# A change to a kernel

A Trainium2 kernel in raw Bass. Each change is traced through the code before it is run; then its result is given, and at the end why.

## The inputs

From the reference program:

~~~python
kernel_name = 'mk_adaln_d1_jaxref_r4_e3b618'
_drawn_inputs = setup_inputs
def setup_inputs(seed: int=0):
    np.random.seed(seed)
    _w = jnp.asarray
    def _L0_attn_setup():
        import jax, jax.numpy as jnp
        import numpy as np
        import math
        HIDDEN = 256
        key = jax.random.key(seed)
        kx, kq, kk, kv = jax.random.split(key, 4)
        B, S, H = (4, 1024, HIDDEN)
        scale = 1.0 / math.sqrt(H)
        x = jax.random.normal(kx, (B, S, H), dtype=jnp.float32)
        Wq = jax.random.normal(kq, (H, H), dtype=jnp.float32) * scale
        Wk = jax.random.normal(kk, (H, H), dtype=jnp.float32) * scale
        Wv = jax.random.normal(kv, (H, H), dtype=jnp.float32) * scale
        return {'x': x, 'Wq': Wq, 'Wk': Wk, 'Wv': Wv}
    _L0_attn_in = _L0_attn_setup()
    def _L0_ffn_setup():
        import jax, jax.numpy as jnp
        import numpy as np
        from jax import lax
        D = 256
        E = 8
        F = 1024
        TOP_K = 2
        key = jax.random.key(seed)
        ks = jax.random.split(key, 8)
        s = 0.02
        return {'x': jax.random.normal(ks[0], (4, 512, D), dtype=jnp.float32), 'gate_w': jax.random.normal(ks[1], (D, E), dtype=jnp.float32) * s, 'gate_b': jnp.zeros((E,), dtype=jnp.float32), 'w1': jax.random.normal(ks[2], (E, D, F), dtype=jnp.float32) * s, 'b1': jnp.zeros((E, F), dtype=jnp.float32), 'w2': jax.random.normal(ks[3], (E, F, D), dtype=jnp.float32) * s, 'b2': jnp.zeros((E, D), dtype=jnp.float32)}
    _L0_ffn_in = _L0_ffn_setup()
    _L0_c = _w((lambda *s: np.random.randn(*s).astype(np.float32) * 0.05)(8, 256))
    _L0_wmod = _w((lambda *s: np.random.randn(*s).astype(np.float32) * 0.05)(256, 6 * 256) * 256 ** (-0.5))
    _d = {'L0_attn_x': _L0_attn_in['x'], 'L0_attn_Wq': _L0_attn_in['Wq'], 'L0_attn_Wk': _L0_attn_in['Wk'], 'L0_attn_Wv': _L0_attn_in['Wv'], 'L0_ffn_gate_w': _L0_ffn_in['gate_w'], 'L0_ffn_gate_b': _L0_ffn_in['gate_b'], 'L0_ffn_w1': _L0_ffn_in['w1'], 'L0_ffn_b1': _L0_ffn_in['b1'], 'L0_ffn_w2': _L0_ffn_in['w2'], 'L0_ffn_b2': _L0_ffn_in['b2'], 'L0_c': _L0_c, 'L0_wmod': _L0_wmod}
    _x0 = _d['L0_attn_x']
    _d['L0_attn_x'] = jax.random.normal(jax.random.fold_in(jax.random.key(seed), 1), (8, 512, 256), dtype=_x0.dtype)
    del _x0
    return _d
def setup_inputs(seed=0):
    import zlib
    import numpy as np
    out = dict(_drawn_inputs(seed))
    spreads = {'L0_ffn_gate_b': (0.0, 0.49), 'L0_ffn_b1': (0.0, 0.8), 'L0_ffn_b2': (0.0, 0.45)}
    factors = {'L0_ffn_w1': 2.913, 'L0_ffn_w2': 2.717}
    for name, (base, spread) in spreads.items():
        noise = np.random.default_rng([zlib.crc32(name.encode()), seed]).standard_normal(out[name].shape)
        drawn = base * np.exp(spread * noise) if base else spread * noise
        out[name] = jnp.asarray(drawn.astype(out[name].dtype))
    for name, factor in factors.items():
        out[name] = (out[name] * factor).astype(out[name].dtype)
    return out
~~~

## The kernel

This version passes the check below. Parts that the changes do not touch are left out, as marked.

~~~python
from contextlib import ExitStack
import concourse.bass as bass
from concourse import mybir
from concourse.alu_op_type import AluOpType as ALU
F32 = mybir.dt.float32
F32R = mybir.dt.float32r
BF16 = mybir.dt.bfloat16
I32 = mybir.dt.int32
U32 = mybir.dt.uint32
ACT = mybir.ActivationFunctionType
AX = mybir.AxisListType
P = 128
B, S, D = 8, 512, 256
NB = S // P
KD = D // P
E, F = 8, 1024
KF = F // P
NT = B * S
TT = 256
TB = TT // P
CAP = NT + TT
TILES = 2 * NT // TT + E
GB, RW, ID, ROW = D, 2 * D, 2 * D + E, 2 * D + 2 * E
AUX = ROW - D
FAR = 1 << 20
EPS = 1e-5
MASKED = -3.0e38
LAG = 4
class Batch:
    def __init__(self, val, half, pair):
        self.val, self.half, self.pair = val, half, pair
    def next(self):
        return Batch(self.val + 1, 1 - self.half, self.pair + self.half)
    def prev(self):
        return Batch(self.val - 1, 1 - self.half, self.pair - (1 - self.half))
def wait(eng, sem, count):
    if isinstance(count, int) and count <= 0:
        return
    eng.wait_ge(sem, count)
class Chain:
    def __init__(self, eng, sem, per, times):
        self.eng, self.sem, self.per, self.base, self.n = eng, sem, per, times * per, 0
    def step(self, ins):
        self.n += 1
        assert self.n <= self.per
        ins.then_inc(self.sem, 1)
    def done(self):
        self.eng.wait_ge(self.sem, self.base + self.n)
def over_batches(eng, iteration):
    first = Batch(0, 0, 0)
    iteration(None, first, None, None)
    iteration(first, first.next(), first, None)
    with eng.Fori(0, (B - 4) // 2) as m:
        for k in (Batch(2 * m + 1, 1, m), Batch(2 * m + 2, 0, m + 1)):
            iteration(k, k.next(), k, k.prev())
    for n in range(B - 3, B + 1):
        k = Batch(n, n % 2, n // 2)
        iteration(k, k.next() if n + 1 < B else None, k if n < B else None, k.prev())
def there(b, more=0):
    return b is not None and not (isinstance(b.val, int) and b.val + more >= B)
def over_experts(eng, expert):
    with eng.Fori(0, (E - 2) // 2) as m:
        expert(2 * m, 0, 2)
        expert(2 * m + 1, 1, 2)
    expert(E - 2, 0, 1)
    expert(E - 1, 1, 0)
def layer(nc, x, Wq, Wk, Wv, gate_w, gate_b, w1, b1, w2, b2, c, wmod, out):
    ctx = ExitStack()
    with ctx:
        def sb(name, shape, dt=F32, where=ctx):
            return where.enter_context(nc.sbuf_tensor(name, shape, dt))
        def sem(name):
            return ctx.enter_context(nc.semaphore(name))
        lists = nc.dram_tensor("lists", [E * CAP, ROW], F32).ap()
        modd = nc.dram_tensor("modd", [B, 6 * D], F32).ap()
# ... lines 76 to 113 left out
        gbias = s1("gbias", [P, NB, E])
# ... lines 115 to 151 left out
        rows = s1("rows", [P, 2 * NB, ROW])
# ... lines 153 to 161 left out
        before = s1("before", [P, NB + 1, E], BF16)
# ... lines 163 to 187 left out
        ps = ctx.enter_context(nc.psum_tensor("ps", [P, 8, 512], F32))
        BANK_T, BANK_QA, BANK_QB, BANK_S, BANK_P, BANK_O = 0, 2, 3, 4, 6, 7
        BANK_H, BANK_Y, BANK_X, BANK_YT = 0, 4, 6, 7
        w_in = sem("w_in")
# ... lines 192 to 195 left out
        setup_dve = sem("setup_dve")
        mod_out = sem("mod_out")
        xa_in = [sem(f"xa_in{n}") for n in range(2)]
        xr_in = [sem(f"xr_in{n}") for n in range(2)]
        mb_in = [sem(f"mb_in{n}") for n in range(2)]
        gb_in = [sem(f"gb_in{n}") for n in range(2)]
        x1_out = [sem(f"x1_out{n}") for n in range(2)]
        scattered = [sem(f"scattered{n}") for n in range(2)]
        mt_ready = sem("mt_ready")
        l1a, l1b, l2a, l2b = sem("l1a"), sem("l1b"), sem("l2a"), sem("l2b")
        l1_act, l2_act = sem("l1_act"), sem("l2_act")
        xn_ready = sem("xn_ready")
        t_done = sem("t_done")
        h_full = sem("h_full")
        h_hi, h_lo = sem("h_hi"), sem("h_lo")
        q_done, q_hi, q_lo = sem("q_done"), sem("q_hi"), sem("q_lo")
        v_done, v_hi, v_lo = sem("v_done"), sem("v_hi"), sem("v_lo")
        s_done, neg_max, p_exp = sem("s_done"), sem("neg_max"), sem("p_exp")
        pt_done, pt_hi, pt_lo = sem("pt_done"), sem("pt_hi"), sem("pt_lo")
        o_done, r_inv, o_scaled = sem("o_done"), sem("r_inv"), sem("o_scaled")
        x1_ready = sem("x1_ready")
        h2_mid, h2_ready = sem("h2_mid"), sem("h2_ready")
        gt_done, g_full = sem("gt_done"), sem("g_full")
        lg_done, lg_read = sem("lg_done"), sem("lg_read")
        ra_s, rb_s, rc_s = sem("ra_s"), sem("rb_s"), sem("rc_s")
        el_done = sem("el_done")
        ps_done, ps_read = sem("ps_done"), sem("ps_read")
        cnt_done, tab_s = sem("cnt_done"), sem("tab_s")
        passed = sem("passed")
        over = sem("over")
        pad_out = sem("pad_out")
        st_in = sem("st_in")
        w_hi, w_lo = sem("w_hi"), sem("w_lo")
        b_cur, w_cur = sem("b_cur"), sem("w_cur")
        xt_in, aux_in = sem("xt_in"), sem("aux_in")
        x_done = sem("x_done")
        x_hi, x_lo = sem("x_hi"), sem("x_lo")
        m1_done, g_act, g_hi, g_lo = sem("m1_done"), sem("g_act"), sem("g_hi"), sem("g_lo")
        m2_done, y_act, yt_done, y_sc = sem("m2_done"), sem("y_act"), sem("yt_done"), sem("y_sc")
        added = sem("added")
        clear = sem("clear")
        L1A, L1B, L2A, L2B, RA, RB, RC = 9, 3, 9, 3, 18, 6, 5
        N_TAB = 10
        block = ctx.enter_context(nc.Block())
        def phase_over(eng):
            eng.wait_ge(over, 4)
        def tile_range(eng, e):
            def load(col, low, high):
                at = tab[0:1, col:col + 1] if isinstance(col, int) else tab[0:1, bass.ds(col, 1)]
                return eng.value_load(at, min_val=low, max_val=high)
            return load(e + 0, 0, TILES - 1), load(e + 1, 1, TILES), load(e + 9, 0, E * CAP)
        def wait_alone(eng, *waits):
            for sm, n in waits:
                wait(eng, sm, n)
            eng.sem_inc(passed, 1)
        @block.sync
        def _(sp):
# ... lines 253 to 260 left out
                (rows80[E * KF:E * (KF + KD), :], b2.rearrange("e (j p) -> (e j) p", p=P)),
            ):
                sp.dma_start(dst, src).then_inc(w_in, 16)
            for i in range(NB):
                sp.dma_start(gbias[:, i, :], gate_b.partition_broadcast(P)) \
                  .then_inc(w_in, 16)
            def at(ap, v):
                return ap[bass.ds(v, 1)]
            def load_xa(b):
                sp.dma_start(xa[b.half][:, :, :], at(xb, b.val).rearrange("a p i d -> p (a i) d")) \
                  .then_inc(xa_in[b.half], 16)
            def load_stage(e):
                sp.dma_start(stage1[:, :, :], at(w1, e).rearrange("a (j p) f -> p (a j) f", p=P)).then_inc(st_in, 16)
                sp.dma_start(stage2[:, :, :], at(w2, e).rearrange("a (j p) d -> p (a j) d", p=P)).then_inc(st_in, 16)
            first = Batch(0, 0, 0)
            load_xa(first)
            load_xa(first.next())
            sp.wait_ge(setup_dve, SETUP_MODS)
            sp.dma_start(modd, mods[:, :, :].rearrange("b m d -> b (m d)")).then_inc(mod_out, 16)
            load_stage(0)
            sp.wait_ge(mod_out, 16)
            def load_batch(b):
                sp.dma_start(xr[b.half][:, :, :], at(xb, b.val).rearrange("a p i d -> p (a i) d")) \
                  .then_inc(xr_in[b.half], 16)
                sp.dma_start(mb[b.half][:, :, :].rearrange("p m d -> p (m d)"),
                             at(modd, b.val)[:, 2 * D:5 * D].rearrange("a d -> (a d)").partition_broadcast(P)).then_inc(mb_in[b.half], 16)
            def load_gb(b):
                sp.dma_start(rows[:, b.half * NB:(b.half + 1) * NB, GB:GB + D],
                             at(modd, b.val)[:, 5 * D:6 * D].rearrange("a d -> (a d)").partition_broadcast(P)
                             .unsqueeze(1).to_broadcast([P, NB, D])).then_inc(gb_in[b.half], 16)
            def iteration(k, a, b, g):
                if k is None:
                    load_batch(a)
                    sp.wait_ge(xn_ready, NB)
                    load_xa(a.next().next())
                    return
                if b is not None:
                    wait(sp, scattered[b.half], 16 * 2 * NB * b.pair)
                    load_gb(b)
                if there(k, 3):
                    wait(sp, xn_ready, NB * (k.val + 2))
                    load_xa(k.next().next().next())
                if a is not None:
                    if g is not None:
                        wait(sp, h2_ready, NB * (g.val + 1))
                        wait(sp, x1_out[g.half], 16 * (g.pair + 1))
                    load_batch(a)
                if b is not None:
                    wait(sp, x1_ready, NB * (b.val + 1))
                    sp.dma_start(at(outb, b.val).rearrange("a p i d -> p (a i) d"), xr[b.half][:, :, :]) \
                      .then_inc(x1_out[b.half], 16)
            over_batches(sp, iteration)
            sp.wait_ge(w_lo, 2)
            load_stage(1)
            phase_over(sp)
            for half in range(2):
                sp.wait_ge(x1_out[half], 16 * (B // 2))
                sp.wait_ge(scattered[half], 16 * 2 * NB * (B // 2))
            with sp.Fori(0, E) as e:
                end = sp.value_load(tab[0:1, bass.ds(e + 17, 1)], min_val=0, max_val=E * CAP - TT)
                sp.dma_start(lists[bass.ds(end, TT), :].rearrange("(s p) c -> p s c", p=P), pad[:, :, :]) \
                  .then_inc(pad_out, 16)
            sp.wait_ge(pad_out, 16 * E)
            def load_xt(row):
                sp.dma_start(xt[:, :, :], lists[bass.ds(row, TT), 0:D].rearrange("(s p) d -> p s d", p=P)) \
                  .then_inc(xt_in, 16)
            def expert(e, half, later):
                lo, hi, base = tile_range(sp, e)
                with sp.Fori(lo, hi) as g:
                    row = nc.s_assert_within(sp.snap(g * TT + base), 0, E * CAP - TT,
                                             skip_runtime_bounds_check_because="a list's tiles lie within it")
                    sp.wait_ge(x_done, g)
                    load_xt(row)
                if later == 2:
                    sp.wait_ge(w_lo, 2 * e + 4)
                    load_stage(e + 2)
            over_experts(sp, expert)
            total = sp.value_load(tab[0:1, E:E + 1], min_val=E, max_val=TILES)
            sp.wait_ge(x_done, total)
            load_xt(0)
        @block.gpsimd
        def _(pool):
            pool.memset(ident[:, :], 0.0).then_inc(consts, 1)
            pool.memset(maskb[:, :], 0.0).then_inc(consts, 1)
            pool.memset(identb[:, :], 0.0).then_inc(consts, 1)
            pool.memset(trib[:, :], 0.0).then_inc(consts, 1)
# ... lines 347 to 378 left out
            def hT_rest(b):
                wait(pool, h_hi, b.val + 1)
                wait(pool, s_done, NB * (b.val - 1))
                pool.tensor_tensor(hl[b.half][:, :, :], hf[:, :, :], hh[b.half][:, :, :].bitcast(F32),
                                   ALU.subtract).then_inc(h_lo, 1)
            def residual(b, i):
                wait(pool, o_scaled, NB * b.val + i + 1)
                if i == 0:
                    wait(pool, xr_in[b.half], 16 * (b.pair + 1))
                pool.tensor_tensor(xr[b.half][:, i, :], xr[b.half][:, i, :], ob[:, i, :], ALU.add) \
                    .then_inc(x1_ready, 1)
            def scatter(b):
                wait_alone(pool, (rc_s, RC * (b.val + 1)), (rb_s, RB * (b.val + 1)),
                           (h2_ready, NB * (b.val + 1)), (gb_in[b.half], 16 * (b.pair + 1)))
                for i in range(NB):
                    for pick in range(2):
                        pool.indirect_dma_start(
                            lists, bass.IndirectOffsetOnAxis(ap=slots[b.half][:, pick, i:i + 1], axis=0),
                            rows[:, b.half * NB + i, :], None).then_inc(scattered[b.half], 16)
            def iteration(k, a, b, g):
                if k is None:
                    normalise(a)
                    hT_rest(a)
                    normalise(a.next())
                    split_rest(0, 0)
                    return
                if a is not None:
                    hT_rest(a)
                for i in range(NB):
                    if b is not None:
                        residual(b, i)
                    if i == 1 and there(a, 1):
                        normalise(a.next())
                if g is not None:
                    scatter(g)
            over_batches(pool, iteration)
            for half in range(2):
                pool.wait_ge(scattered[half], 16 * 2 * NB * (B // 2))
            pool.engine_nop().then_inc(over, 1)
            phase_over(pool)
            pool.wait_ge(clear, 5)
            pool.wait_ge(pad_out, 16 * E)
            for half in range(2):
                pool.wait_ge(x1_out[half], 16 * (B // 2))
            def add_rows(g):
                wait_alone(pool, (y_sc, 2 * g + 2))
                for s in range(TB):
                    pool.indirect_dma_start(
                        out_rows, bass.IndirectOffsetOnAxis(ap=aux_i[:, s, ID - D:ID - D + 1], axis=0),
                        ysc[:, s, :], None, compute_op=ALU.add, bounds_check=NT - 1, oob_is_err=False) \
                        .then_inc(added, 16)
                wait_alone(pool, (added, 32 * g + 32))
            def expert(e, half, later):
                lo, hi, base = tile_range(pool, e)
                if later:
                    pool.wait_ge(m2_done, lo)
                    split_rest(e + 1, 1 - half)
                with pool.Fori(lo, hi) as g:
                    row = nc.s_assert_within(pool.snap(g * TT + base), 0, E * CAP - TT,
                                             skip_runtime_bounds_check_because="a list's tiles lie within it")
                    add_rows(g)
                    pool.dma_start(aux[:, :, :], lists[bass.ds(row, TT), D:ROW]
                                   .rearrange("(s p) d -> p s d", p=P)).then_inc(aux_in, 16)
            over_experts(pool, expert)
            total = pool.value_load(tab[0:1, E:E + 1], min_val=E, max_val=TILES)
            add_rows(total)
        @block.scalar
        def _(act):
            act.preload_act_table_set("natural_log_exp_and_others")
            act.wait_ge(setup_dve, 1)
            act.activation(ecT[:, :, :], cT[:, :, :], ACT.Exp, scale=-1.0).then_inc(setup_act, 1)
            def seed(b, sem_in, per, buf, sem_out):
                wait(act, sem_in, per * (b.val + 1))
# ... lines 452 to 491 left out
            def iteration(k, a, b, g):
                if k is None:
                    seed(a, l1a, L1A, ln1, l1_act)
                    hT(a)
                    for m in range(KD):
                        queries_hi(a, m)
                    for p in range(2):
                        values_hi(a, p)
                    seed(a.next(), l1a, L1A, ln1, l1_act)
                    return
                if g is not None:
                    seed(g, l2a, L2A, ln2, l2_act)
                if a is not None:
                    hT(a)
                if b is not None:
                    exps(b, 0)
                    exps(b, 1)
                    probs_hi(b, 0)
                    exps(b, 2)
                    probs_hi(b, 1)
                if a is not None:
                    queries_hi(a, 0)
                    queries_hi(a, 1)
                    if there(a, 1):
                        seed(a.next(), l1a, L1A, ln1, l1_act)
                if g is not None:
                    h2T(g)
                if b is not None:
                    exps(b, 3)
                    probs_hi(b, 2)
                if a is not None:
                    values_hi(a, 0)
                    values_hi(a, 1)
                if b is not None:
                    probs_hi(b, 3)
                if g is not None:
                    exp_gap(g)
            over_batches(act, iteration)
            act.preload_act_table_set("gelu_and_others")
            act.wait_ge(el_done, B)
            act.sem_inc(over, 1)
            phase_over(act)
            def tokens_hi(n):
                act.wait_ge(x_done, n)
                act.activation(xth[:, :, :], ps[:, BANK_X, :].rearrange("p (j t) -> p j t", j=KD), ACT.Copy) \
                   .then_inc(x_hi, 1)
            tokens_hi(1)
            def expert(e, half, later):
                lo, hi, base = tile_range(act, e)
                wait(act, b_cur, e + 1)
                with act.Fori(lo, hi) as g:
                    for j in range(KF):
                        act.wait_ge(m1_done, KF * g + j + 1)
                        act.activation(gf[:, j, :], ps[:, BANK_H + j % 4, 0:TT], ACT.Gelu,
                                       bias=bcur[half][:, j:j + 1]).then_inc(g_act, 1)
                    tokens_hi(g + 2)
                    act.wait_ge(m2_done, g + 1)
                    act.wait_ge(yt_done, g + 1)
                    for j in range(KD):
                        act.activation(yT[:, j, :], ps[:, BANK_Y + j, 0:TT], ACT.Identity,
                                       bias=bcur[half][:, KF + j:KF + j + 1]).then_inc(y_act, 1)
            over_experts(act, expert)
        @block.vector
        def _(dve):
            ch = Chain(dve, setup_dve, 64, 0)
            dve.wait_ge(consts, 9)
            dve.wait_ge(setup_pe, 1)
            ch.step(dve.tensor_copy(cT[:, :, :], ps[:, 0, 0:KD * B].rearrange("p (j b) -> p j b", j=KD)))
# ... lines 560 to 597 left out
            ch.done()
            assert ch.n == SETUP_ALL, ch.n
            dve.wait_ge(iotas, 7)
            def prepare(e, half):
                dve.tensor_scalar(bcur[half][:, 0:KF], biasT[:, bass.ds(e * KF, KF)], 0.0, None, ALU.add)
                dve.tensor_scalar(bcur[half][:, KF:KF + KD], biasT[:, bass.ds(e * KD + E * KF, KD)], 0.0, None,
                                  ALU.add).then_inc(b_cur, 1)
                wait(dve, st_in, 32 * (e + 1))
                dve.tensor_copy(w1h[half][:, :, :], stage1[:, :, :]).then_inc(w_hi, 1)
                dve.tensor_copy(w2h[half][:, :, :], stage2[:, :, :]).then_inc(w_hi, 1)
            def spread(b, xin, st, mv, ln, chain):
                for i in range(NB):
                    chain.step(dve.bn_stats(st[:, i, :], xin[b.half][:, i, :]))
                wait_alone(dve, (chain.sem, chain.base + chain.n))
                for i in range(NB):
                    chain.step(dve.bn_aggr(mv[:, i, :], st[:, i, :]))
                chain.done()
                chain.step(dve.tensor_scalar(ln[:, 0, :], mv[:, :, 1], EPS, None, ALU.add))
# ... lines 616 to 620 left out
                chain.step(dve.scalar_tensor_tensor(r[:, :], ln[:, 3, :], 1.5, ln[:, 2, :], ALU.add, ALU.mult))
            def norm1_a(b):
                wait(dve, xn_ready, NB * b.val)
                wait(dve, xa_in[b.half], 16 * (b.pair + 1))
                spread(b, xa, st1, mv1, ln1, Chain(dve, l1a, L1A, b.val))
            def norm1_b(b):
                wait(dve, l1_act, 2 * b.val + 2)
                refine(ln1, r1, Chain(dve, l1b, L1B, b.val))
            def mod_columns(b):
# ... lines 630 to 649 left out
            def probs_lo(b, i):
                wait(dve, pt_hi, NB * b.val + i + 1)
                dve.tensor_tensor(ptl[i % 2][:, 0:i + 1, :],
                                  ps[:, BANK_P, 0:(i + 1) * P].rearrange("p (j q) -> p j q", q=P),
                                  pth[i % 2][:, 0:i + 1, :].bitcast(F32), ALU.subtract).then_inc(pt_lo, 1)
            def scale_out(b, i):
                wait(dve, o_done, NB * b.val + i + 1)
                if i == 0:
                    wait(dve, mb_in[b.half], 16 * (b.pair + 1))
                dve.reciprocal(rinv[:, i:i + 1], rsum[:, i:i + 1]).then_inc(r_inv, 1)
                wait(dve, r_inv, NB * b.val + i + 1)
                wait(dve, x1_ready, NB * (b.val - 1) + i + 1)
                dve.scalar_tensor_tensor(ob[:, i, :], ps[:, BANK_O, (i % 2) * D:(i % 2 + 1) * D], rinv[:, i:i + 1],
                                         mb[b.half][:, 0, :], ALU.mult, ALU.mult).then_inc(o_scaled, 1)
            def norm2_a(b):
                wait(dve, x1_ready, NB * (b.val + 1))
                spread(b, xr, st2, mv2, ln2, Chain(dve, l2a, L2A, b.val))
            def norm2_b(b):
                wait(dve, l2_act, 2 * b.val + 2)
                chain = Chain(dve, l2b, L2B, b.val)
                refine(ln2, r2, chain)
                chain.done()
                wait(dve, scattered[b.half], 16 * 2 * NB * b.pair)
                for i in range(NB):
                    row = rows[:, b.half * NB + i, 0:D]
                    dve.scalar_tensor_tensor(row, xr[b.half][:, i, :], mv2[:, i, 0:1], mb[b.half][:, 2, :],
                                             ALU.subtract, ALU.mult).then_inc(h2_mid, 1)
                for i in range(NB):
                    row = rows[:, b.half * NB + i, 0:D]
# ... lines 679 to 681 left out
            def route_a(b):
                wait(dve, lg_done, b.val + 1)
                chain = Chain(dve, ra_s, RA, b.val)
                dve.tensor_tensor(lg[:, :, :], ps[:, BANK_QB, 0:NB * E].rearrange("p (i e) -> p i e", e=E),
                                  gbias[:, :, :], ALU.add).then_inc(lg_read, 1)
                wait_alone(dve, (lg_read, b.val + 1))
                for i in range(NB):
                    chain.step(dve.max(mx[:, i, :], lg[:, i, :]))
                wait_alone(dve, (chain.sem, chain.base + chain.n))
                for i in range(NB):
                    chain.step(dve.max_index(mxi[:, i, :], mx[:, i, :], lg[:, i, :]))
                chain.done()
# ... lines 694 to 820 left out
                dve.memset(aux_i[:, s, ID - D:ID - D + 1], FAR).then_inc(clear, 1)
            dve.wait_ge(clear, 5)
            def tokens_lo(n):
                dve.wait_ge(x_hi, n)
                dve.tensor_tensor(xtl[:, :, :], ps[:, BANK_X, :].rearrange("p (j t) -> p j t", j=KD),
                                  xth[:, :, :].bitcast(F32), ALU.subtract).then_inc(x_lo, 1)
            tokens_lo(1)
            def weigh_before(g):
                dve.wait_ge(yt_done, g + 1)
                dve.wait_ge(w_cur, g)
                dve.wait_ge(added, 32 * g)
                for s in range(TB):
                    dve.scalar_tensor_tensor(ysc[:, s, :], ps[:, BANK_YT, s * D:(s + 1) * D], wcur[:, s, :],
                                             aux[:, s, 0:D], ALU.mult, ALU.mult).then_inc(y_sc, 1)
            def expert(e, half, later):
                lo, hi, base = tile_range(dve, e)
                if later:
                    dve.wait_ge(y_act, KD * lo)
                    prepare(e + 1, 1 - half)
                with dve.Fori(lo, hi) as g:
                    for j in range(KF):
                        dve.wait_ge(g_act, KF * g + j + 1)
                        dve.tensor_copy(gh[:, j, :], gf[:, j, :]).then_inc(g_hi, 1)
                        dve.wait_ge(g_hi, KF * g + j + 1)
                        dve.tensor_tensor(gl[:, j, :], gf[:, j, :], gh[:, j, :].bitcast(F32), ALU.subtract) \
                           .then_inc(g_lo, 1)
                        if j == 2:
                            weigh_before(g)
                    tokens_lo(g + 2)
                    dve.wait_ge(aux_in, 16 * g + 16)
                    dve.tensor_scalar(wcur[:, :, :], aux[:, :, bass.ds(e + (RW - D), 1)], 0.0, None, ALU.add) \
                       .then_inc(w_cur, 1)
            over_experts(dve, expert)
            total = dve.value_load(tab[0:1, E:E + 1], min_val=E, max_val=TILES)
            weigh_before(total)
        @block.tensor
        def _(pe):
            def three(out_, wh, wl, xh, xl, start, stop):
                pe.matmul(out_, wh, xh, start=start, stop=False)
                pe.matmul(out_, wh, xl, start=False, stop=False)
                return pe.matmul(out_, wl, xh, start=False, stop=stop)
            pe.wait_ge(consts, 9)
            pe.wait_ge(w_in, 16 * (8 + NB))
            for j in range(KD):
                pe.transpose(ps[:, 0, j * B:(j + 1) * B], c_s[:, j * P:(j + 1) * P], ident[0:B, 0:B])
            rb80 = E * (KF + KD)
            pe.transpose(ps[:, 0, 16:16 + rb80], rows80[:, :], ident[0:rb80, 0:rb80]).then_inc(setup_pe, 1)
            pe.wait_ge(setup_dve, SETUP_SILU)
            for n in range(3):
                for j in range(KD):
                    mm = pe.matmul(ps[0:B, 3 + n, :], cT[:, j, :], wmod_s[:, j, n * 512:(n + 1) * 512],
# ... lines 872 to 878 left out
                for oj in range(KD):
                    pe.matmul(ps[:, 2, hj * D:(hj + 1) * D], wq_s[:, oj, hj * P:(hj + 1) * P], wk_s[:, oj, :],
                              start=(oj == 0), stop=(oj == KD - 1))
            pe.wait_ge(setup_dve, SETUP_MODS)
            for n in range(2):
                for j in range(KD):
                    mm = pe.transpose(ps[:, 6, (n * KD + j) * B:(n * KD + j + 1) * B],
                                      mods[:, n, j * P:(j + 1) * P], ident[0:B, 0:B])
            mm.then_inc(setup_pe, 2)
            pe.wait_ge(setup_dve, SETUP_ALL)
            def tokens_T(b):
                wait(pe, xn_ready, NB * (b.val + 1))
                wait(pe, g_full, KD * (b.val - 2))
                for i in range(NB):
                    for j in range(KD):
# ... lines 894 to 980 left out
            def iteration(k, a, b, g):
                if k is None:
                    tokens_T(a)
                    for m in range(KD):
                        queries(a, m)
                    for p in range(2):
                        values(a, p)
                    return
                if a is not None:
                    tokens_T(a)
                if b is not None:
                    scores(b, 0)
                    scores(b, 1)
                    probs_T(b, 0)
                    attend(b, 0)
                    scores(b, 2)
                    probs_T(b, 1)
                    attend(b, 1)
                if a is not None:
                    queries(a, 0)
                    queries(a, 1)
                if g is not None:
                    h2_T(g)
                if b is not None:
                    scores(b, 3)
                    probs_T(b, 2)
                    attend(b, 2)
                if a is not None:
                    values(a, 0)
                if g is not None:
                    logits(g)
                if a is not None:
                    values(a, 1)
                if b is not None:
                    probs_T(b, 3)
                    attend(b, 3)
                if g is not None:
                    places(g)
# ... lines 1019 to 1023 left out
            def tile_T(n):
                pe.wait_ge(xt_in, 16 * n + 16)
                for s in range(TB):
                    for j in range(KD):
                        mm = pe.transpose(ps[:, BANK_X, j * TT + s * P:j * TT + (s + 1) * P],
                                          xt[:, s, j * P:(j + 1) * P], ident[:, :])
                mm.then_inc(x_done, 1)
            def result_T(g):
                pe.wait_ge(y_act, KD * g)
                pe.wait_ge(y_sc, TB * g)
                for s in range(TB):
                    for j in range(KD):
                        mm = pe.transpose(ps[:, BANK_YT, s * D + j * P:s * D + (j + 1) * P],
                                          yT[:, j, s * P:(s + 1) * P], ident[:, :])
                mm.then_inc(yt_done, 1)
            def up(g, j, half):
                cols = slice(j * P, (j + 1) * P)
                if j == 0:
                    pe.wait_ge(x_lo, g + 1)
                if j >= 4:
                    pe.wait_ge(g_act, KF * g + j - 3)
                for n in range(KD):
                    mm = three(ps[:, BANK_H + j % 4, 0:TT], w1h[half][:, n, cols], w1l[half][:, n, cols],
                               xth[:, n, :], xtl[:, n, :], n == 0, n == KD - 1)
                mm.then_inc(m1_done, 1)
            def down(g, j, half):
                pe.wait_ge(g_lo, KF * g + j + 1)
                for n in range(KD):
                    cols = slice(n * P, (n + 1) * P)
                    mm = three(ps[:, BANK_Y + n, 0:TT], w2h[half][:, j, cols], w2l[half][:, j, cols],
# ... lines 1054 to 1057 left out
            def expert(e, half, later):
                lo, hi, base = tile_range(pe, e)
                wait_alone(pe, (w_lo, 2 * e + 2))
                with pe.Fori(lo, hi) as g:
                    for j in range(KF):
                        up(g, j, half)
                        if j == 1:
                            result_T(g)
                        if j >= LAG:
                            down(g, j - LAG, half)
                    tile_T(g + 1)
                    for j in range(KF - LAG, KF):
                        down(g, j, half)
# ... lines 1071 to 1073 left out
SETUP_SILU = 4
SETUP_MODS = SETUP_SILU + 3 + 8
SETUP_ALL = SETUP_MODS + 8
_INS = ["L0_attn_x", "L0_attn_Wq", "L0_attn_Wk", "L0_attn_Wv", "L0_ffn_gate_w", "L0_ffn_gate_b",
        "L0_ffn_w1", "L0_ffn_b1", "L0_ffn_w2", "L0_ffn_b2", "L0_c", "L0_wmod"]
def kernel(**inputs):
    import numpy as np
# ... lines 1081 to 1084 left out
    for name in _INS:
        a = np.ascontiguousarray(inputs[name])
        arrays[f"in_{name}"] = a
        args.append(nc.dram_tensor(f"in_{name}", a.shape, mybir.dt.from_np(a.dtype), kind="ExternalInput").ap())
    args.append(nc.dram_tensor("out_0", (B, S, D), F32, kind="ExternalOutput").ap())
# ... lines 1090 to 1093 left out
~~~

## The check

Each version is built for the chip and then run in the instruction-level simulator with its race detector on. The run must end, and the outputs must be finite and agree with the reference within bounds. A version can fail by a data race, a semaphore race, a deadlock, NaN or inf, wrong values, a read of memory that it has not written, or a refusal by the build. The simulator fills memory that was never written with NaN and refuses most reads of bytes that still belong to an earlier tile.

## Change 1, to the kernel above

~~~diff
--- before.py
+++ after.py
@@ -36,16 +36,21 @@
 def wait(eng, sem, count):
     if isinstance(count, int) and count <= 0:
         return
-    eng.wait_ge(sem, count)
+    eng.wait_ge(sem, count + 1)
+def start(eng, *sems):
+    for sem in sems:
+        eng.sem_inc(sem, 1)
 class Chain:
     def __init__(self, eng, sem, per, times):
         self.eng, self.sem, self.per, self.base, self.n = eng, sem, per, times * per, 0
+    def so_far(self):
+        return self.sem, self.base + self.n
     def step(self, ins):
         self.n += 1
         assert self.n <= self.per
         ins.then_inc(self.sem, 1)
     def done(self):
-        self.eng.wait_ge(self.sem, self.base + self.n)
+        wait(self.eng, *self.so_far())
 def over_batches(eng, iteration):
     first = Batch(0, 0, 0)
     iteration(None, first, None, None)
@@ -201,6 +206,7 @@
         gb_in = [sem(f"gb_in{n}") for n in range(2)]
         x1_out = [sem(f"x1_out{n}") for n in range(2)]
         scattered = [sem(f"scattered{n}") for n in range(2)]
+        rows_free = sem("rows_free")
         mt_ready = sem("mt_ready")
         l1a, l1b, l2a, l2b = sem("l1a"), sem("l1b"), sem("l2a"), sem("l2b")
         l1_act, l2_act = sem("l1_act"), sem("l2_act")
@@ -233,6 +239,8 @@
         m1_done, g_act, g_hi, g_lo = sem("m1_done"), sem("g_act"), sem("g_hi"), sem("g_lo")
         m2_done, y_act, yt_done, y_sc = sem("m2_done"), sem("y_act"), sem("yt_done"), sem("y_sc")
         added = sem("added")
+        y_free = sem("y_free")
+        dma_sems = [*xa_in, *xr_in, *mb_in, *gb_in, *x1_out, *scattered, added, aux_in, xt_in, st_in]
         clear = sem("clear")
         L1A, L1B, L2A, L2B, RA, RB, RC = 9, 3, 9, 3, 18, 6, 5
         N_TAB = 10
@@ -246,7 +254,7 @@
             return load(e + 0, 0, TILES - 1), load(e + 1, 1, TILES), load(e + 9, 0, E * CAP)
         def wait_alone(eng, *waits):
             for sm, n in waits:
-                wait(eng, sm, n)
+                (eng.wait_ge if any(sm is d for d in dma_sems) else lambda *w: wait(eng, *w))(sm, n)
             eng.sem_inc(passed, 1)
         @block.sync
         def _(sp):
@@ -275,7 +283,7 @@
             first = Batch(0, 0, 0)
             load_xa(first)
             load_xa(first.next())
-            sp.wait_ge(setup_dve, SETUP_MODS)
+            wait(sp, setup_dve, SETUP_MODS)
             sp.dma_start(modd, mods[:, :, :].rearrange("b m d -> b (m d)")).then_inc(mod_out, 16)
             load_stage(0)
             sp.wait_ge(mod_out, 16)
@@ -291,26 +299,25 @@
             def iteration(k, a, b, g):
                 if k is None:
                     load_batch(a)
-                    sp.wait_ge(xn_ready, NB)
+                    wait(sp, xn_ready, NB)
                     load_xa(a.next().next())
                     return
-                if b is not None:
-                    wait(sp, scattered[b.half], 16 * 2 * NB * b.pair)
-                    load_gb(b)
                 if there(k, 3):
                     wait(sp, xn_ready, NB * (k.val + 2))
                     load_xa(k.next().next().next())
                 if a is not None:
                     if g is not None:
                         wait(sp, h2_ready, NB * (g.val + 1))
-                        wait(sp, x1_out[g.half], 16 * (g.pair + 1))
+                        sp.wait_ge(x1_out[g.half], 16 * (g.pair + 1))
                     load_batch(a)
                 if b is not None:
                     wait(sp, x1_ready, NB * (b.val + 1))
                     sp.dma_start(at(outb, b.val).rearrange("a p i d -> p (a i) d"), xr[b.half][:, :, :]) \
                       .then_inc(x1_out[b.half], 16)
+                    wait(sp, rows_free, b.val - 1)
+                    load_gb(b)
             over_batches(sp, iteration)
-            sp.wait_ge(w_lo, 2)
+            wait(sp, w_lo, 2)
             load_stage(1)
             phase_over(sp)
             for half in range(2):
@@ -329,17 +336,18 @@
                 with sp.Fori(lo, hi) as g:
                     row = nc.s_assert_within(sp.snap(g * TT + base), 0, E * CAP - TT,
                                              skip_runtime_bounds_check_because="a list's tiles lie within it")
-                    sp.wait_ge(x_done, g)
+                    wait(sp, x_done, g)
                     load_xt(row)
                 if later == 2:
-                    sp.wait_ge(w_lo, 2 * e + 4)
+                    wait(sp, w_lo, 2 * e + 4)
                     load_stage(e + 2)
             over_experts(sp, expert)
             total = sp.value_load(tab[0:1, E:E + 1], min_val=E, max_val=TILES)
-            sp.wait_ge(x_done, total)
+            wait(sp, x_done, total)
             load_xt(0)
         @block.gpsimd
         def _(pool):
+            start(pool, xn_ready, h_lo, x1_ready, w_lo, rows_free, y_free)
             pool.memset(ident[:, :], 0.0).then_inc(consts, 1)
             pool.memset(maskb[:, :], 0.0).then_inc(consts, 1)
             pool.memset(identb[:, :], 0.0).then_inc(consts, 1)
@@ -384,12 +392,16 @@
             def residual(b, i):
                 wait(pool, o_scaled, NB * b.val + i + 1)
                 if i == 0:
-                    wait(pool, xr_in[b.half], 16 * (b.pair + 1))
+                    pool.wait_ge(xr_in[b.half], 16 * (b.pair + 1))
                 pool.tensor_tensor(xr[b.half][:, i, :], xr[b.half][:, i, :], ob[:, i, :], ALU.add) \
                     .then_inc(x1_ready, 1)
             def scatter(b):
                 wait_alone(pool, (rc_s, RC * (b.val + 1)), (rb_s, RB * (b.val + 1)),
                            (h2_ready, NB * (b.val + 1)), (gb_in[b.half], 16 * (b.pair + 1)))
+                if there(b.prev()) and not (isinstance(b.val, int) and b.val == 0):
+                    last = b.prev()
+                    wait_alone(pool, (scattered[last.half], 16 * 2 * NB * (last.pair + 1)))
+                    pool.sem_inc(rows_free, 1)
                 for i in range(NB):
                     for pick in range(2):
                         pool.indirect_dma_start(
@@ -428,10 +440,11 @@
                         ysc[:, s, :], None, compute_op=ALU.add, bounds_check=NT - 1, oob_is_err=False) \
                         .then_inc(added, 16)
                 wait_alone(pool, (added, 32 * g + 32))
+                pool.sem_inc(y_free, 1)
             def expert(e, half, later):
                 lo, hi, base = tile_range(pool, e)
                 if later:
-                    pool.wait_ge(m2_done, lo)
+                    wait(pool, m2_done, lo)
                     split_rest(e + 1, 1 - half)
                 with pool.Fori(lo, hi) as g:
                     row = nc.s_assert_within(pool.snap(g * TT + base), 0, E * CAP - TT,
@@ -444,8 +457,9 @@
             add_rows(total)
         @block.scalar
         def _(act):
+            start(act, h_full, q_hi, v_hi, p_exp, pt_hi, g_full, el_done, l1_act, l2_act, x_hi, g_act, y_act)
             act.preload_act_table_set("natural_log_exp_and_others")
-            act.wait_ge(setup_dve, 1)
+            wait(act, setup_dve, 1)
             act.activation(ecT[:, :, :], cT[:, :, :], ACT.Exp, scale=-1.0).then_inc(setup_act, 1)
             def seed(b, sem_in, per, buf, sem_out):
                 wait(act, sem_in, per * (b.val + 1))
@@ -528,11 +542,11 @@
                     exp_gap(g)
             over_batches(act, iteration)
             act.preload_act_table_set("gelu_and_others")
-            act.wait_ge(el_done, B)
+            wait(act, el_done, B)
             act.sem_inc(over, 1)
             phase_over(act)
             def tokens_hi(n):
-                act.wait_ge(x_done, n)
+                wait(act, x_done, n)
                 act.activation(xth[:, :, :], ps[:, BANK_X, :].rearrange("p (j t) -> p j t", j=KD), ACT.Copy) \
                    .then_inc(x_hi, 1)
             tokens_hi(1)
@@ -541,18 +555,21 @@
                 wait(act, b_cur, e + 1)
                 with act.Fori(lo, hi) as g:
                     for j in range(KF):
-                        act.wait_ge(m1_done, KF * g + j + 1)
+                        wait(act, m1_done, KF * g + j + 1)
                         act.activation(gf[:, j, :], ps[:, BANK_H + j % 4, 0:TT], ACT.Gelu,
                                        bias=bcur[half][:, j:j + 1]).then_inc(g_act, 1)
                     tokens_hi(g + 2)
-                    act.wait_ge(m2_done, g + 1)
-                    act.wait_ge(yt_done, g + 1)
+                    wait(act, m2_done, g + 1)
+                    wait(act, yt_done, g + 1)
                     for j in range(KD):
                         act.activation(yT[:, j, :], ps[:, BANK_Y + j, 0:TT], ACT.Identity,
                                        bias=bcur[half][:, KF + j:KF + j + 1]).then_inc(y_act, 1)
             over_experts(act, expert)
         @block.vector
         def _(dve):
+            start(dve, setup_dve, tab_s, mt_ready, l1a, l1b, l2a, l2b, h_hi, q_lo, v_lo, neg_max, pt_lo, r_inv, o_scaled,
+                       h2_mid, h2_ready, lg_read, ra_s, rb_s, rc_s, ps_read, w_hi, b_cur, w_cur, x_lo, g_hi,
+                       g_lo, y_sc)
             ch = Chain(dve, setup_dve, 64, 0)
             dve.wait_ge(consts, 9)
             dve.wait_ge(setup_pe, 1)
@@ -602,13 +619,13 @@
                 dve.tensor_scalar(bcur[half][:, 0:KF], biasT[:, bass.ds(e * KF, KF)], 0.0, None, ALU.add)
                 dve.tensor_scalar(bcur[half][:, KF:KF + KD], biasT[:, bass.ds(e * KD + E * KF, KD)], 0.0, None,
                                   ALU.add).then_inc(b_cur, 1)
-                wait(dve, st_in, 32 * (e + 1))
+                dve.wait_ge(st_in, 32 * (e + 1))
                 dve.tensor_copy(w1h[half][:, :, :], stage1[:, :, :]).then_inc(w_hi, 1)
                 dve.tensor_copy(w2h[half][:, :, :], stage2[:, :, :]).then_inc(w_hi, 1)
             def spread(b, xin, st, mv, ln, chain):
                 for i in range(NB):
                     chain.step(dve.bn_stats(st[:, i, :], xin[b.half][:, i, :]))
-                wait_alone(dve, (chain.sem, chain.base + chain.n))
+                wait_alone(dve, chain.so_far())
                 for i in range(NB):
                     chain.step(dve.bn_aggr(mv[:, i, :], st[:, i, :]))
                 chain.done()
@@ -621,7 +638,7 @@
                 chain.step(dve.scalar_tensor_tensor(r[:, :], ln[:, 3, :], 1.5, ln[:, 2, :], ALU.add, ALU.mult))
             def norm1_a(b):
                 wait(dve, xn_ready, NB * b.val)
-                wait(dve, xa_in[b.half], 16 * (b.pair + 1))
+                dve.wait_ge(xa_in[b.half], 16 * (b.pair + 1))
                 spread(b, xa, st1, mv1, ln1, Chain(dve, l1a, L1A, b.val))
             def norm1_b(b):
                 wait(dve, l1_act, 2 * b.val + 2)
@@ -655,7 +672,7 @@
             def scale_out(b, i):
                 wait(dve, o_done, NB * b.val + i + 1)
                 if i == 0:
-                    wait(dve, mb_in[b.half], 16 * (b.pair + 1))
+                    dve.wait_ge(mb_in[b.half], 16 * (b.pair + 1))
                 dve.reciprocal(rinv[:, i:i + 1], rsum[:, i:i + 1]).then_inc(r_inv, 1)
                 wait(dve, r_inv, NB * b.val + i + 1)
                 wait(dve, x1_ready, NB * (b.val - 1) + i + 1)
@@ -669,7 +686,7 @@
                 chain = Chain(dve, l2b, L2B, b.val)
                 refine(ln2, r2, chain)
                 chain.done()
-                wait(dve, scattered[b.half], 16 * 2 * NB * b.pair)
+                wait(dve, rows_free, b.val - 1)
                 for i in range(NB):
                     row = rows[:, b.half * NB + i, 0:D]
                     dve.scalar_tensor_tensor(row, xr[b.half][:, i, :], mv2[:, i, 0:1], mb[b.half][:, 2, :],
@@ -687,7 +704,7 @@
                 wait_alone(dve, (lg_read, b.val + 1))
                 for i in range(NB):
                     chain.step(dve.max(mx[:, i, :], lg[:, i, :]))
-                wait_alone(dve, (chain.sem, chain.base + chain.n))
+                wait_alone(dve, chain.so_far())
                 for i in range(NB):
                     chain.step(dve.max_index(mxi[:, i, :], mx[:, i, :], lg[:, i, :]))
                 chain.done()
@@ -821,27 +838,27 @@
                 dve.memset(aux_i[:, s, ID - D:ID - D + 1], FAR).then_inc(clear, 1)
             dve.wait_ge(clear, 5)
             def tokens_lo(n):
-                dve.wait_ge(x_hi, n)
+                wait(dve, x_hi, n)
                 dve.tensor_tensor(xtl[:, :, :], ps[:, BANK_X, :].rearrange("p (j t) -> p j t", j=KD),
                                   xth[:, :, :].bitcast(F32), ALU.subtract).then_inc(x_lo, 1)
             tokens_lo(1)
             def weigh_before(g):
-                dve.wait_ge(yt_done, g + 1)
-                dve.wait_ge(w_cur, g)
-                dve.wait_ge(added, 32 * g)
+                wait(dve, yt_done, g + 1)
+                wait(dve, w_cur, g)
+                wait(dve, y_free, g)
                 for s in range(TB):
                     dve.scalar_tensor_tensor(ysc[:, s, :], ps[:, BANK_YT, s * D:(s + 1) * D], wcur[:, s, :],
                                              aux[:, s, 0:D], ALU.mult, ALU.mult).then_inc(y_sc, 1)
             def expert(e, half, later):
                 lo, hi, base = tile_range(dve, e)
                 if later:
-                    dve.wait_ge(y_act, KD * lo)
+                    wait(dve, y_act, KD * lo)
                     prepare(e + 1, 1 - half)
                 with dve.Fori(lo, hi) as g:
                     for j in range(KF):
-                        dve.wait_ge(g_act, KF * g + j + 1)
+                        wait(dve, g_act, KF * g + j + 1)
                         dve.tensor_copy(gh[:, j, :], gf[:, j, :]).then_inc(g_hi, 1)
-                        dve.wait_ge(g_hi, KF * g + j + 1)
+                        wait(dve, g_hi, KF * g + j + 1)
                         dve.tensor_tensor(gl[:, j, :], gf[:, j, :], gh[:, j, :].bitcast(F32), ALU.subtract) \
                            .then_inc(g_lo, 1)
                         if j == 2:
@@ -855,6 +872,8 @@
             weigh_before(total)
         @block.tensor
         def _(pe):
+            start(pe, t_done, q_done, v_done, s_done, pt_done, o_done, gt_done, lg_done, ps_done, x_done,
+                      m1_done, m2_done, yt_done)
             def three(out_, wh, wl, xh, xl, start, stop):
                 pe.matmul(out_, wh, xh, start=start, stop=False)
                 pe.matmul(out_, wh, xl, start=False, stop=False)
@@ -865,7 +884,7 @@
                 pe.transpose(ps[:, 0, j * B:(j + 1) * B], c_s[:, j * P:(j + 1) * P], ident[0:B, 0:B])
             rb80 = E * (KF + KD)
             pe.transpose(ps[:, 0, 16:16 + rb80], rows80[:, :], ident[0:rb80, 0:rb80]).then_inc(setup_pe, 1)
-            pe.wait_ge(setup_dve, SETUP_SILU)
+            wait(pe, setup_dve, SETUP_SILU)
             for n in range(3):
                 for j in range(KD):
                     mm = pe.matmul(ps[0:B, 3 + n, :], cT[:, j, :], wmod_s[:, j, n * 512:(n + 1) * 512],
@@ -879,13 +898,13 @@
                 for oj in range(KD):
                     pe.matmul(ps[:, 2, hj * D:(hj + 1) * D], wq_s[:, oj, hj * P:(hj + 1) * P], wk_s[:, oj, :],
                               start=(oj == 0), stop=(oj == KD - 1))
-            pe.wait_ge(setup_dve, SETUP_MODS)
+            wait(pe, setup_dve, SETUP_MODS)
             for n in range(2):
                 for j in range(KD):
                     mm = pe.transpose(ps[:, 6, (n * KD + j) * B:(n * KD + j + 1) * B],
                                       mods[:, n, j * P:(j + 1) * P], ident[0:B, 0:B])
             mm.then_inc(setup_pe, 2)
-            pe.wait_ge(setup_dve, SETUP_ALL)
+            wait(pe, setup_dve, SETUP_ALL)
             def tokens_T(b):
                 wait(pe, xn_ready, NB * (b.val + 1))
                 wait(pe, g_full, KD * (b.val - 2))
@@ -1029,8 +1048,8 @@
                                           xt[:, s, j * P:(j + 1) * P], ident[:, :])
                 mm.then_inc(x_done, 1)
             def result_T(g):
-                pe.wait_ge(y_act, KD * g)
-                pe.wait_ge(y_sc, TB * g)
+                wait(pe, y_act, KD * g)
+                wait(pe, y_sc, TB * g)
                 for s in range(TB):
                     for j in range(KD):
                         mm = pe.transpose(ps[:, BANK_YT, s * D + j * P:s * D + (j + 1) * P],
@@ -1039,15 +1058,15 @@
             def up(g, j, half):
                 cols = slice(j * P, (j + 1) * P)
                 if j == 0:
-                    pe.wait_ge(x_lo, g + 1)
+                    wait(pe, x_lo, g + 1)
                 if j >= 4:
-                    pe.wait_ge(g_act, KF * g + j - 3)
+                    wait(pe, g_act, KF * g + j - 3)
                 for n in range(KD):
                     mm = three(ps[:, BANK_H + j % 4, 0:TT], w1h[half][:, n, cols], w1l[half][:, n, cols],
                                xth[:, n, :], xtl[:, n, :], n == 0, n == KD - 1)
                 mm.then_inc(m1_done, 1)
             def down(g, j, half):
-                pe.wait_ge(g_lo, KF * g + j + 1)
+                wait(pe, g_lo, KF * g + j + 1)
                 for n in range(KD):
                     cols = slice(n * P, (n + 1) * P)
                     mm = three(ps[:, BANK_Y + n, 0:TT], w2h[half][:, j, cols], w2l[half][:, j, cols],
~~~

### Trace

1. Hunks in order.
 - `wait` now waits for `count + 1`; `start` raises semaphores by 1; `Chain.done` goes through `wait`, and `so_far` is new.
 - New semaphores are `rows_free` and `y_free`; the list `dma_sems` is new. `wait_alone` picks a raw `wait_ge` for members of that list.
 - sync: engine waits go through `wait`. `load_gb` moves behind the output store and waits on `rows_free` instead of `scattered`. This touches `rows[..., GB:]`.
 - gpsimd: `start` of six semaphores. `scatter` gains a wait on the previous batch's `scattered` and a `rows_free` increment. `add_rows` increments `y_free`.
 - scalar, vector, tensor: `start` lists, raw waits turned into `wait`, DMA waits turned raw. `norm2_b` waits on `rows_free`; `weigh_before` waits on `y_free`.

2. Does the offset balance? A started semaphore holds one extra, and `wait` asks for one extra. On sync, `wait(sp, x_done, g)` at g = 0 asks for 1, and tensor's `start` supplies it. `xn_ready`, `h2_ready`, `x1_ready`, `w_lo` and `setup_dve` appear in the gpsimd or vector lists. The raw waits still printed name `mod_out`, `x1_out`, `scattered`, `pad_out`, `consts`, `setup_pe`, `iotas`, `w_in`, `xt_in`, `aux_in`, `xr_in`, `xa_in`, `mb_in`, `st_in`, `clear`, `over`, and `gb_in` and `added` (through `wait_alone`), and none of these is started. The printed waits balance.

3. Does a `wait` still name a DMA semaphore, which would ask for 17 where 16 arrive? The printed ones (`xr_in`, `xa_in`, `mb_in`, `st_in`, `x1_out`) became raw. In `scatter`, `gb_in` goes through `wait_alone` and is in `dma_sems`. Lines of `normalise`, `mod_columns`, `split_rest`, `route_b` and others are left out, so nothing is claimed there.

4. Chains: `Chain(dve, l1a, L1A, b.val)` has base 9·b.val, and its first `wait_alone(dve, chain.so_far())` asks for 4 + 1 at b = 0. The semaphore holds 1 + 4 after four `bn_stats`. `setup_dve` at the end holds 1 + SETUP_ALL, and tensor asks for the same. Closed.

5. `y_free`: `add_rows(0)` waits for both of its `y_sc` increments, issues two scatters, waits for `added` ≥ 32, then makes `y_free` 2. `weigh_before(1)` asks for 1 + 1 = 2, which is met only after that. A middle trip g = 5 asks for 6, and the value is 6 after `add_rows(4)`. The first trip g = 0 asks for 1, given by `start`. The final `weigh_before(total)` needs `add_rows(total - 1)`, the last loop trip. `ysc` is safe.

6. `rows_free`: which calls of `scatter` increment it? The guard is `there(b.prev()) and not (isinstance(b.val, int) and b.val == 0)`. Batch 0 is meant to be skipped only if its `val` is a Python int. Where is `scatter` called with batch 0? `over_batches` makes `iteration(None, first, None, None)` and `iteration(first, first.next(), first, None)`, both with g None. The next call is inside `eng.Fori(0, 2)` with k = `Batch(2 * m + 1, 1, m)` and g = `k.prev()`. So g.val is the expression 2m, g.half = 0, g.pair = m. At m = 0 that is batch 0, but `val` is no int, so the guard is true and the code is emitted for every trip.

7. What does it do at m = 0? `last` has val 2m − 1, half 1, pair m − 1. Its wait is `scattered[1]` ≥ 128·m = 0, which passes at once. Then `pool.sem_inc(rows_free, 1)` runs. So `rows_free` is 1 from `start`, 2 at the head of scatter(0), 3 at the head of scatter(1), and b + 2 at the head of scatter(b). The head of scatter(b) has waited only for scatter(b − 1).

8. What do the consumers need? Batch b uses the half of `rows` that scatter(b − 2) reads. Completion of scatter(b − 2) is known at the head of scatter(b − 1), where the value becomes b + 1. Sync asks `wait(sp, rows_free, b.val - 1)`, that is `rows_free` ≥ b. That value is reached at the head of scatter(b − 2), before its own DMAs are even issued. For b = 2: the need is ≥ 3, the request is ≥ 2, and scatter(0)'s head supplies 2. For b = 1 the request is 1, harmless because half 1 has no earlier reader. For b = 7 the request is 7, given by the head of scatter(5), which has seen scatter(4) done and not scatter(5).

9. Does something else order `load_gb(2)` behind scatter(0)? Sync in iteration 2 waits for `x1_ready` of batch 2 (13 counting the start), then stores, then loads. `x1_ready` comes from `residual(2, i)` on gpsimd in its iteration 2, which follows the issue of scatter(0) in iteration 1 but precedes the head of scatter(1), at the end of iteration 2. Issue is not completion: the Trainium skill's DMA page says a DMA's data is known to be done only by its full completion count, and nothing orders DMAs across engines.

10. The other sync waits are `h2_ready` of batch 1, `x1_out[1]` and `xn_ready`. Is a `scattered[0]` wait behind any of them? The printed waits on `scattered` are in the heads of `scatter` and after the loop only. The `h2_ready` of batch 1 comes from `norm2_b(1)`, which asks `rows_free` ≥ 1. None carries scatter(0)'s completion. The sources of scatter(0), `rows[:, 0 * NB + i, :]`, cover GB to GB + D, and `load_gb(2)` writes exactly those bytes in half 0. Read and write stand unordered.

11. `norm2_b(2)` has the same short count on columns 0 to D. Whether later vector waits order it cannot be told, since part of the vector iteration order is left out; step 10 does not need it.

12. Could the moved `load_gb` deadlock? Scatter(b) waits for `gb_in` of b, loaded in sync iteration b; that needs `x1_ready` of b and scatter(b − 2)'s head, both earlier on gpsimd. No cycle.

13. Forecast: the offset scheme balances and `y_free` holds. The fault is `rows_free`, one too high from scatter(0) onward, so `load_gb(2)` and later loads overwrite rows that an earlier scatter may still be reading. The missing order exists on every schedule, even if the scatter usually finishes in time, so values may look right. A race report over `rows` is the expected first failure.

Verdict before the run: it fails with a data race (chance of passing: 13 in 100).

### Result

The version failed with a data race.

~~~text
RaceCondition: Single-core race (core 0)
WRITE(rows) without proper synchronization with prior op READ(rows) that updates scattered0 to 32, but this WRITE only waited on scattered0 >= 0. Both are SDMA packets (numbered per (queue, engine) ring, over the whole run, in the order their producers registered them): prior is packets on SWDGE queue 0 (qPoolDynamic) engines 0,1,2,3,4,5,6,7,8,9,10,11,12,13,14,15 (#1 on engine 0); current is packets on HWDGE queue of SP (qSPDynamicHW) engines 0,1,2,3,4,5,6,7,8,9,10,11,12,13,14,15 (#34 on engine 0): different DMA queues, and nothing but a waited semaphore orders packets across queues. Remedy: w [cut]
Prior Instruction I-649 :  PL DMACopy out=[dt.float32@lists_set:[[528, 34816], [1, 528]]] in=[dt.float32@rows_set:[[4224, 128], [1, 528]], dt.int32@slots0_set+4:[[8, 128], [1, 1]], R[Pool_last_index_647]] queue=qPoolDynamic mode=Copy oob_is_err=True cce_op=AluOpType.bypass single_packet=False ant_dge_precooked=False  update:S[scattered0]+=16
Current Instruction I-180 :  SP DMACopy out=[dt.float32@rows_set+256:[[4224, 128], [528, 4], [1, 256]], R64[SP_bcreg0_lo:SP_bcreg0_hi]] in=[dt.float32@modd_set:R[SP_tmp_178][[0, 128], [0, 4], [1, 256]], R64[SP_bcreg0_lo:SP_bcreg0_hi]] queue=qSPDynamicHW mode=Copy oob_is_err=True cce_op=AluOpType.bypass single_packet=False ant_dge_precooked=True  update:S[gb_in0]+=16
~~~

## Trying a fix

Steps 6 to 10 found this: `I-180` is `load_gb(2)` writing half 0 of `rows`, `I-649` a DMA of scatter(0) that updates `scattered0` to 32. Both `rows_free` waits, in sync and in `norm2_b`, need one more count, matching the head of scatter(b - 1).

~~~diff
--- before.py
+++ after.py
@@ -315,5 +315,5 @@
                     sp.dma_start(at(outb, b.val).rearrange("a p i d -> p (a i) d"), xr[b.half][:, :, :]) \
                       .then_inc(x1_out[b.half], 16)
-                    wait(sp, rows_free, b.val - 1)
+                    wait(sp, rows_free, b.val)
                     load_gb(b)
             over_batches(sp, iteration)
@@ -687,5 +687,5 @@
                 refine(ln2, r2, chain)
                 chain.done()
-                wait(dve, rows_free, b.val - 1)
+                wait(dve, rows_free, b.val)
                 for i in range(NB):
                     row = rows[:, b.half * NB + i, 0:D]
~~~

Batch b now asks for b + 1, first reached at the head of scatter(b - 1), after scatter(b - 2) has completed. Batch 7 asks for 8, and the head of scatter(6) supplies it. Batch 1 waits needlessly for the head of scatter(0), which does not need `load_gb(1)`. The main risk is a deadlock in the left-out vector order, if `norm2_b(b)` precedes the `rc_s` steps of batch b - 1; that order seems unlikely. Chance of passing: 77 in 100.

The patched version passed the check.

The run confirms that raising both waits removes the reported race and brings no deadlock; the patched version was not run on a chip. The patch cures the fault. It also makes `load_gb(1)` and `norm2_b(1)` wait for the head of `scatter(0)`, an order that neither needs, since no earlier scatter reads half 1. No run tested the `norm2_b` hunk alone. The words "that order seems unlikely" in the try guessed at left-out vector lines. The guard in `scatter`, which never spares batch 0, could still be dropped.

## Why change 1 failed

The deciding rule is in the message and in the Trainium skill's DMA page: only a waited completion semaphore orders DMAs on different queues. Before the change, `wait(sp, scattered[b.half], 16 * 2 * NB * b.pair)` supplied that order ahead of `load_gb(b)`, and `norm2_b` had the same count. A chip could scatter the wrong gate values too (not run).

The trace in hindsight. Steps 6 to 8 decided it, and they hold. Step 9 rightly refused issue order as completion order.

The results settle the race on `rows` columns from 256. The shortfall in `norm2_b`, step 11, was left open because part of the vector order is not printed. The message does not name it, and the patched version has raised that wait as well, so its pass does not tell whether the raise was needed there. Step 3 claimed nothing about `wait` calls that name DMA semaphores in left-out lines; the first run does not settle them, but the patched version passed with those lines as they stand.

To carry over. When a DMA completion count is replaced by a relayed counter, tabulate its value at each increment against what that increment has actually waited for, and test any first-trip guard with the loop's symbolic index.
